# A change to a kernel

A Trainium2 kernel in raw Bass. Each change is traced through the code before it is run; then its result is given, and at the end why.

## The inputs

The reference program's inputs, by name, type and shape:

~~~text
x: float32 [8, 128, 256]
ctx_2048: float32 [8, 128, 256]
mask_BxSxS2_ff0: float32 [8, 128, 128]
mask_BxS2_bk0: bool [8, 128]
g_xattn: float32 [4]
g_ffn: float32 [4]
L0_xattn_ssm_kernel: float32 [16, 256]
L0_xattn_D: float32 [16]
L0_ffn_router_w: float32 [32, 256]
L0_ffn_e_bias: float32 [32]
L0_ffn_W_gate: float32 [32, 256, 128]
L0_ffn_W_up: float32 [32, 256, 128]
L0_ffn_W_down: float32 [32, 128, 256]
L0_ffn_shared_gate: float32 [256, 256]
L0_ffn_shared_up: float32 [256, 256]
L0_ffn_shared_down: float32 [256, 256]
L1_xattn_Wq: float32 [256, 256]
L1_xattn_bq: float32 [256]
L1_xattn_Wkv: float32 [256, 512]
L1_xattn_bkv: float32 [512]
L1_xattn_Wp: float32 [256, 256]
L1_xattn_bp: float32 [256]
L1_ffn_router_w: float32 [16, 256]
L1_ffn_router_bias: float32 [16]
L1_ffn_Wu: float32 [16, 256, 128]
L1_ffn_Wg: float32 [16, 256, 128]
L1_ffn_Wd: float32 [16, 128, 256]
L1_ffn_Su: float32 [1, 256, 256]
L1_ffn_Sg: float32 [1, 256, 256]
L1_ffn_Sd: float32 [1, 256, 256]
L2_xattn_Wq: float32 [256, 256]
L2_xattn_bq: float32 [256]
L2_xattn_Wk: float32 [256, 256]
L2_xattn_bk: float32 [256]
L2_xattn_Wv: float32 [256, 256]
L2_xattn_bv: float32 [256]
L2_ffn_gate_w: float32 [1024, 256]
L2_ffn_gate_b: float32 [1024]
L2_ffn_val_w: float32 [1024, 256]
L2_ffn_val_b: float32 [1024]
L2_ffn_out_w: float32 [256, 1024]
L2_ffn_out_b: float32 [256]
L3_ffn_Wg: float32 [256, 8]
L3_ffn_w1: float32 [8, 256, 1024]
L3_ffn_w2: float32 [8, 1024, 256]
~~~

## The kernel

This version passes the check below. Parts that the changes do not touch are left out, as marked.

~~~python
from contextlib import ExitStack
import concourse.bass as bass
from concourse import mybir
P = 128
NT = 8
T = P * NT
D = 256
DC = D // P
LN_EPS = 1e-5
MAGIC = 12582912.0
F32 = mybir.dt.float32
BF16 = mybir.dt.bfloat16
# ... lines 13 to 20 left out
class Chain:
    def __init__(self, eng, sem):
        self.eng, self.sem, self.n = eng, sem, 0
    def mark(self, ins):
        self.n += 1
        return ins.then_inc(self.sem, 1)
    def wait(self):
        self.eng.wait_ge(self.sem, self.n)
    def step(self, ins):
        self.mark(ins)
        self.wait()
def build(nc, A, out):
    ctx = ExitStack()
    sems = {}
    def sem(name):
        if name not in sems:
            sems[name] = ctx.enter_context(nc.semaphore(name))
        return sems[name]
    def sb(name, shape, dt=F32):
        return ctx.enter_context(nc.sbuf_tensor(name, shape, dt))
    with ctx:
        psum = ctx.enter_context(nc.psum_tensor("psum", [P, 8 * 512], F32))
        bank = [psum[:, i * 512:(i + 1) * 512] for i in range(8)]
        x = sb("x", [P, NT, D])
        xn = sb("xn", [P, NT, D])
        xnT = sb("xnT", [P, DC, T])
        ctok = sb("ctok", [P, NT, D])
        cT = sb("cT", [P, DC, T])
# ... lines 49 to 56 left out
        mv = sb("mv", [P, NT, 2])
        std = sb("std", [P, NT])
        rstd = sb("rstd", [P, NT])
        newt = sb("newt", [P, NT])
        var_eps = sb("var_eps", [P, NT])
        both = sb("both", [P, ARENA + WRING])
        arena = both[:, 0:ARENA]
        wring = both[:, ARENA:ARENA + WRING]
        class Region:
            def __init__(self, buf, size):
                self.buf, self.at, self.size = buf, 0, size
# ... lines 68 to 98 left out
        def merge_stats(seq):
            if unmerged:
                seq.wait()
            for t in unmerged:
                seq.mark(nc.vector.bn_aggr(mv[:, t, :], stats[:, t, :]))
            unmerged.clear()
        def tile_stats(seq, tiles):
            merge_stats(seq)
# ... lines 107 to 138 stand in the diff
        def transpose_T(pe, src, blocks, before_tile=None):
            for half in range(2):
                for t in range(4):
                    if before_tile:
                        before_tile(half * 4 + t)
                    for c in range(DC):
                        last = nc.tensor.transpose(bank[2 * half + c][:, t * P:(t + 1) * P],
                                                   src[:, half * 4 + t, c * P:(c + 1) * P], ident[:])
# ... lines 147 to 153 stand in the diff
        cTr = r.f32(DC, T)
        flip = r.f32(P)
# ... lines 156 to 162 left out
        def l0x_sync(sp):
            sp.dma_start(ctok[:], A["ctx"].rearrange("b s d -> s b d")).then_inc(sem("ctx_loaded"), 16)
# ... lines 165 to 170 left out
        def l0x_scalar(act):
# ... lines 172 to 175 left out
            evacuate_T(act, cT, sem("cT_blocks"), sem("cT_ready"), 0)
# ... lines 177 to 208 left out
        def l0x_tensor(pe):
            pe.wait_ge(sem("ident_ready"), 3)
            pe.wait_ge(sem("ctx_loaded"), 16)
            transpose_T(pe, ctok, sem("cT_blocks"))
# ... lines 213 to 218 left out
            pe.wait_ge(sem("xnT_ready"), 4)
# ... lines 220 to 236 left out
        def l0x_vector(dve, seq):
            ln_vector(dve, seq, 0)
            dve.wait_ge(sem("xnT_ready"), 4)
            for h in range(H0):
# ... lines 241 to 244 left out
                for c in range(DC):
                    q = xnT[:, c, :].rearrange("p (b s) -> p b s", b=NT)[:, :, h * HD0:(h + 1) * HD0]
# ... lines 247 to 254 left out
            dve.wait_ge(sem("tg_ready"), 1)
            for t in range(0, NT, 2):
# ... lines 257 to 262 stand in the diff
                                                        x[:, t:t + 2, :].rearrange("p a d -> p (a d)"),
                                                        ALU.mult, ALU.add))
            seq.wait()
            tile_stats(seq, (NT - 2, NT - 1))
        def added_up(before, **counts):
            return {what: before.get(what, 0) + n for what, n in counts.items()}
        class Moe:
            BIG = 8192.0
            def __init__(self, name, E, K, C, gate, rows_buf, r, stores, earlier=None):
                self.name, self.E, self.K, self.C, self.gate = name, E, K, C, gate
                self.slots = E * C
                self.y_done = 16 * stores
                self.before = earlier.totals() if earlier else {}
                self.blocks = self.slots // P
                self.part = 4 * ((self.blocks + 11) // 12)
                assert self.slots % P == 0
                self.x_dram = nc.dram_tensor(f"{name}_x_dram", [self.slots + K * T, D], F32)
                self.y_dram = nc.dram_tensor(f"{name}_y_dram", [self.slots, D], F32)
                self.rows = rows_buf
                self.rowsT = r.f32(DC, self.slots)
                self.weight = r.f32(NT, E)
                self.sel = r.f32(NT, E)
                self.selb = r.bf16(NT, E)
                self.keep = r.f32(NT, E)
                self.code = r.f32(NT, E)
                self.wkeep = r.f32(NT, E)
                self.code8 = r.f32(NT, 8)
                self.kcode = r.f32(NT, K)
                self.kept = r.f32(NT, K)
                self.slot = r.f32(NT, K)
                self.idx_f = r.f32(NT, K)
                self.match = r.f32(NT, K, E)
                self.kweight = r.f32(NT, K)
                self.gathered = r.f32(8, D)
                self.code_base = sb(f"{name}_code_base", [P, E])
                self.spare = sb(f"{name}_spare", [P, NT, K])
                self.idx_to = sb(f"{name}_idx_to", [P, NT, K], I32)
                self.idx_from = sb(f"{name}_idx_from", [P, NT, K], I32)
            def sem(self, what):
                return sem(f"moe_{what}")
            def wait(self, eng, what, n):
                eng.wait_ge(self.sem(what), n + self.before.get(what, 0))
# ... lines 305 to 309 left out
            def clear_rows(self, sp):
                sp.wait_ge(sem("small_consts"), 1)
                sp.dma_start(self.x_dram[0:self.slots, :].rearrange("(g p) d -> p g d", p=P),
                             bcast(zeros[:], 1, self.blocks)).then_inc(self.sem("cleared"), 16)
# ... lines 314 to 318 left out
            def positions_tensor(self, pe, ps):
                E = self.E
# ... lines 321 to 328 left out
            def slots_vector(self, dve, seq, ps):
                E, K = self.E, self.K
# ... lines 331 to 351 left out
            def scatter_gpsimd(self, pool):
                self.wait(pool, "idx_ready", 2)
                self.wait(pool, "cleared", 16)
                for t in range(NT):
                    for k in range(self.K):
                        nc.gpsimd.indirect_dma_start(
                            out=self.x_dram[:, :], out_offset=bass.IndirectOffsetOnAxis(ap=self.idx_to[:, t, k:k + 1], axis=0),
                            in_=xn[:, t, :], in_offset=None).then_inc(self.sem("scattered"), 16)
            def load_rows_sync(self, sp):
                self.wait(sp, "scattered", 16 * NT * self.K)
                rows = self.x_dram[0:self.slots, :].rearrange("(g p) d -> p g d", p=P)
                for n in range(3):
                    some = slice(self.part * n, min(self.part * (n + 1), self.blocks))
                    sp.dma_start(self.rows[:, some, :], rows[:, some, :]).then_inc(self.sem(f"part{n}_loaded"), 16)
            def rows_tensor(self, pe):
                n = 0
                for g0 in range(0, self.blocks, 4):
                    self.wait(pe, f"part{g0 // self.part}_loaded", 16)
# ... lines 370 to 416 left out
        class Dense:
            def __init__(self, name, n, gate, w, loaded, hid, scratch, scale=None, earlier=0, ends=False):
                self.name, self.n, self.gate, self.w, self.loaded = name, n, gate, w, loaded
                self.hid, self.scratch, self.scale, self.earlier = hid, scratch, scale, earlier
                self.ends = ends
            def sem(self, what):
                return sem(f"dense_{what}")
            def wait(self, eng, what, n):
                per_chunk = 4 if what in ("down_done", "x_added") else 2
                eng.wait_ge(self.sem(what), n + per_chunk * self.earlier)
# ... lines 427 to 451 left out
            def tensor(self, pe):
                for m in range(self.n + 1):
                    if m < self.n:
                        self.up_tensor(pe, m)
                    if m:
                        self.down_tensor(pe, m - 1)
# ... lines 458 to 465 left out
            def vector(self, dve, seq):
# ... lines 467 to 474 left out
                def down(m):
                    for v in range(4 * m, 4 * m + 4):
# ... lines 477 to 488 left out
                        else:
                            for i in range(2):
                                ins = nc.vector.scalar_tensor_tensor(x[:, t + i, :], bank[4 + v % 4][:, i * D:(i + 1) * D],
# ... lines 492 to 509 left out
        before = sb("before", [P, P], BF16)
# ... lines 511 to 566 left out
        def l0f_gpsimd2(pool):
            moe0.scatter_gpsimd(pool)
# ... lines 569 to 577 stand in the diff
            last.then_inc(sem("router0_done"), 1)
            moe0.positions_tensor(pe, bank[5])
# ... lines 580 to 638 left out
        def l0f_vector(dve, seq):
# ... lines 640 to 672 left out
            moe0.wait(dve, "rowsT_ready", (moe0.blocks + 3) // 4 * DC)
# ... lines 674 to 708 left out
        wq2 = sb("wq2", [P, DC, D])
# ... lines 710 to 760 left out
        def l1x_sync(sp):
            sp.wait_ge(sem("small_consts"), 4)
            for dst, src in ((wq2[:], A["l1_wq"].rearrange("(c p) n -> p c n", p=P)),
# ... lines 764 to 769 left out
                sp.dma_start(dst, src).then_inc(sem("l1x_loaded"), 16)
# ... lines 771 to 796 left out
        def turned2(eng, n):
            if turned_by_tensor(n):
                eng.wait_ge(sem("rT2_by_scalar"), tensor_turns(n + 1))
            else:
                by_dma = sum(not turned_by_tensor(m) for m in range(n % RSLOTS2, n + 1, RSLOTS2))
                eng.wait_ge(sem(f"rT2_ready{n % RSLOTS2}"), 16 * by_dma)
# ... lines 803 to 808 left out
        def pair_copied(eng, n):
            eng.wait_ge(sem("qkT2_ready"), n + 1)
            if n >= H2 // 2:
                eng.wait_ge(sem("qT2_ready"), n + 1 - H2 // 2)
        def l1x_values_tensor(pe):
            pe.wait_ge(sem("l1x_loaded"), L1X_LOADS)
            for f in range(DC):
                for half in range(2):
                    for c in range(DC):
                        last = nc.tensor.matmul(bank[2 * f + half], wkv2[:, c, D + f * P:D + (f + 1) * P],
                                                cT[:, c, half * 512:(half + 1) * 512], start=(c == 0), stop=(c == DC - 1))
# ... lines 820 to 827 stand in the diff
                    if t % 2:
                        last.then_inc(sem("qk2_done"), 1)
            def turn_pairs(src, numbers):
                for n in numbers:
                    if n >= 4:
                        pair_copied(pe, n - 4)
                    for t in range(NT):
                        last = nc.tensor.transpose(bf(4 + n % 4)[:, t * P:(t + 1) * P],
                                                   src[:, t, 2 * (n % 8):2 * (n % 8) + 2, :].rearrange("p a b -> p (a b)"), identb[:])
                    last.then_inc(sem("qkT2_blocks"), 1)
            project(4, cT, wkv2[:, :, 0:D])
# ... lines 839 to 846 stand in the diff
                for c in range(DC):
# ... lines 848 to 872 left out
            def values(n):
# ... lines 874 to 878 left out
                dst = bank[6][:, (h % GH2 * NT + t) * HD2:(h % GH2 * NT + t + 1) * HD2]
# ... lines 880 to 897 left out
            for t in range(NT):
                ps = bank[4 + t // 2][:, t % 2 * D:(t % 2 + 1) * D]
# ... lines 900 to 953 left out
        def l1x_values_vector(dve, seq):
# ... lines 955 to 961 left out
            nc.vector.tensor_scalar(vi2, vT2, MAGIC, None, ALU.subtract).then_inc(sem("vi2_ready"), 1)
        def take2(dve, seq, j, dst, first, n, banks=4):
# ... lines 964 to 975 left out
        def times2(src, by):
            v3 = src.rearrange("p t (h d) -> p (t h) d", h=H2)
            return nc.vector.tensor_tensor(v3, v3, bcast(by, 2, HD2), ALU.mult)
        def round2(src):
            flat = src.rearrange("p t d -> p (t d)")
            return nc.vector.tensor_scalar(flat, flat, MAGIC, MAGIC, ALU.add, ALU.subtract)
        def combine0_vector(dve, seq):
            k3 = kf2.rearrange("p t (h d) -> p (t h) d", h=H2)
            ka = ka2.rearrange("p t h r -> p (t h) r")
            def part(i):
                dve.wait_ge(sem("ka2_high"), i + 1)
                dve.wait_ge(sem("kd2_ready"), i + 1)
                return nc.vector.tensor_tensor(k3 if i == 0 else ka[:, :, 2 * HD2:3 * HD2], k3,
                                               ka[:, :, i * HD2:(i + 1) * HD2], ALU.subtract)
            meanwhile = (
                (2, lambda: seq.mark(nc.vector.memset(ka[:, :, 3 * HD2:ROWS], 0.0))),
                (4, lambda: take2(dve, seq, 1, kf2, 4, 0)),
                (8, lambda: steps2(seq, kf2, amk2, sk2, isk2, 1.0)),
                (13, lambda: seq.step(times2(kf2, isk2))),
# ... lines 995 to 1001 stand in the diff
                step()
                done = n
            moe0.combine_vector(dve, done, seq=seq)
        def l1x_vector(dve, seq):
            ln_vector(dve, seq, 2)
            for half in range(2):
                four, some = slice(4 * half, 4 * half + 4), slice(4 * half * H2, (4 * half + 4) * H2)
                qf = qf2[:, four, :]
# ... lines 1010 to 1013 left out
                nc.vector.tensor_copy(qa2[:, four, :, 0:3 * HD2].rearrange("p t h (a d) -> p (t h) a d", a=3),
# ... lines 1015 to 1025 left out
            def scale_out(g):
                dve.wait_ge(sem("e2_ready"), GH2 * NT * (g + 1))
                seq.step(nc.vector.reciprocal(rz2[:, g * GH2:(g + 1) * GH2, :], zs2[:, g * GH2:(g + 1) * GH2, :]))
# ... lines 1029 to 1041 left out
            scale_out(H2 // GH2 - 1)
            for b in range(4):
# ... lines 1044 to 1049 stand in the diff
                                                        ALU.mult, ALU.add))
            seq.wait()
            tile_stats(seq, (NT - 2, NT - 1))
        def small_softmax_vector(dve, seq, n, E, ps, shifted, probs, mx, total):
            dve.wait_ge(sem("router_logits"), n)
            lg = ps[:, 0:NT * E].rearrange("p (t e) -> p t e", t=NT)
            seq.step(nc.vector.tensor_reduce(mx, lg, AX.X, ALU.max))
            nc.vector.tensor_tensor(shifted, lg, bcast(mx, 2, E), ALU.subtract).then_inc(sem("router_shifted"), 1)
            dve.wait_ge(sem("router_exp"), n)
            seq.step(nc.vector.tensor_reduce(total, probs, AX.X, ALU.add))
            seq.step(nc.vector.reciprocal(total, total))
            seq.step(nc.vector.tensor_tensor(probs, probs, bcast(total, 2, E), ALU.mult))
# ... lines 1062 to 1069 stand in the diff
            last.then_inc(sem("router_logits"), 1)
        E3, K3, WN3 = 16, 2, 768
        rw3 = sb("rw3", [P, DC, E3])
        rbias3 = sb("rbias3", [P, E3])
        W3_AT = ARENA + 13 * WN3 - E3 * WN3
        w3 = both[:, W3_AT:W3_AT + E3 * WN3]
# ... lines 1076 to 1081 left out
        probs3 = r.f32(NT, E3)
        shifted3 = r.f32(NT, E3)
        mx3 = r.f32(NT)
        total3 = r.f32(NT)
        val3 = r.f32(NT, E3 + 8)
        top3 = r.f32(NT, 8)
        rep3 = r.f32(NT, E3 + 8)
        sel3 = r.f32(NT, E3)
# ... lines 1090 to 1110 left out
        class Grouped:
            PARTS = ((0, 3), (3, 15), (15, NB3))
            def __init__(self, earlier):
                self.before = earlier.totals()
                self.x_dram = nc.dram_tensor("grouped_x_dram", [NB3 * P, D], F32)
                self.y_dram = nc.dram_tensor("grouped_y_dram", [NB3 * P, D], F32)
            def sem(self, what):
                return sem(f"moe_{what}")
            def wait(self, eng, what, n):
                eng.wait_ge(self.sem(what), n + self.before.get(what, 0))
# ... lines 1121 to 1125 left out
        def block_wait(eng, what, n):
            eng.wait_ge(sem(f"block_{what}"), E0 + n)
        def l1f_sync(sp):
            sp.wait_ge(sem("small_loaded"), 16 * 3)
            sp.dma_start(rw3[:], A["l1_router"].rearrange("(c p) e -> p c e", p=P)).then_inc(sem("small_loaded"), 16)
            sp.dma_start(rbias3[:], A["l1_rbias"].rearrange("(o n) -> o n", o=1).to_broadcast([P, E3])).then_inc(sem("small_loaded"), 16)
        def l1f_sync2(sp):
# ... lines 1133 to 1135 left out
            for n in range(H2 * NT):
                if not turned_by_tensor(n):
                    l1x_turn_sync(sp, n)
                if n % 8 == 3:
                    some = slice(n // 8 * 2, min(n // 8 * 2 + 2, NB3))
# ... lines 1141 to 1144 left out
            for m in range(2):
                sp.dma_start(sh3[:, m, :], A["l1_experts"][E3 + m]).then_inc(sem("shared3_loaded"), 16)
            moe3.wait(sp, "scattered", 16 * NT * K3)
            for n, (lo, hi) in enumerate(moe3.PARTS):
                sp.dma_start(rows3[:, lo:hi, :], rows[:, lo:hi, :]).then_inc(moe3.sem(f"part{n}_loaded"), 16)
            for b in range(NB3):
                block_wait(sp, "y_ready", b + 1)
# ... lines 1152 to 1160 stand in the diff
            nc.tensor.matmul(ps[:, 0:NT * E3], before[:], selb3.rearrange("p t e -> p (t e)"),
                             start=True, stop=False, skip_group_check=True)
            for j in range(NT):
                last = nc.tensor.matmul(ps[:, (j + 1) * E3:(NT + 1) * E3], onesb[:], bcast(selb3[:, j, :], 1, NT - j),
# ... lines 1165 to 1171 left out
            starts = [pe.value_load(w3_offset[0:1, b:b + 1], min_val=0, max_val=(E3 - 1) * WN3) for b in range(NB3)]
            pe.wait_ge(sem("w3_loaded"), 16 * E3)
            def turn_rows(b):
                for n, (lo, hi) in enumerate(moe3.PARTS):
                    if b == lo:
                        moe3.wait(pe, f"part{n}_loaded", 16)
# ... lines 1178 to 1235 left out
        def l1f_vector(dve, seq):
# ... lines 1237 to 1251 left out
            count = bank[5][:, NT * E3:(NT + 1) * E3]
            first, second = scan3[:, 0, :], scan3[:, 1, :]
            seq.step(nc.vector.tensor_scalar(first[:, 8:], count, 63.5, 1.0 / P, ALU.add, ALU.mult))
            seq.step(nc.vector.tensor_scalar(first[:, 8:], first[:, 8:], MAGIC, MAGIC, ALU.add, ALU.subtract))
            for shift in (1, 2, 4, 8):
                seq.step(nc.vector.tensor_tensor(second[:, 8:], first[:, 8:], first[:, 8 - shift:8 + E3 - shift], ALU.add))
                first, second = second, first
            seq.step(nc.vector.tensor_scalar(base3, first[:, 7:7 + E3], -float(P), Moe.BIG, ALU.mult, ALU.add))
            seq.step(nc.vector.scalar_tensor_tensor(code3, pos, -1.0, bcast(base3, 1, NT), ALU.mult, ALU.add))
            seq.step(nc.vector.tensor_tensor(code3, code3, sel3, ALU.mult))
            for t in range(NT):
                seq.mark(nc.vector.max(code3_8[:, t, :], code3[:, t, :]))
# ... lines 1264 to 1267 left out
            seq.step(nc.vector.tensor_tensor(ended3[0:1], bcast(first[0:1, 8:], 1, NB3), bcast(block_no[:], 2, E3), ALU.is_le))
            seq.step(nc.vector.tensor_reduce(owner3[0:1], ended3[0:1], AX.X, ALU.add))
            nc.vector.tensor_scalar(w3_offset[:], owner3[0:1], E3 - 1.0, float(WN3), ALU.min, ALU.mult).then_inc(sem("map3_ready"), 1)
            seq.step(nc.vector.tensor_tensor(match3, bcast(code3, 2, K3), bcast(kcode3, 3, E3), ALU.is_equal))
# ... lines 1272 to 1277 stand in the diff
                    if b >= 2:
                        block_wait(dve, "h_turned", b - 1)
# ... lines 1280 to 1290 left out
            for n in range(NT * K3):
# ... lines 1292 to 1295 left out
                nc.vector.scalar_tensor_tensor(x[:, t, :], rows3[:, n, :], kweight3[:, t, k:k + 1], x[:, t, :],
                                               ALU.mult, ALU.add).then_inc(moe3.sem("added"), 1)
# ... lines 1298 to 1305 stand in the diff
            for t in range(NT):
                for k in range(K3):
                    nc.gpsimd.indirect_dma_start(
                        out=moe3.x_dram[:, :], out_offset=bass.IndirectOffsetOnAxis(ap=idx3[:, t, k:k + 1], axis=0),
                        in_=xn[:, t, :], in_offset=None).then_inc(moe3.sem("scattered"), 16)
# ... lines 1311 to 1318 left out
        wx4 = SH0[:].rearrange("p m n -> p (m n)").rearrange("p (j c n) -> p j c n", j=3, c=DC)
        bqk4 = sb("bqk4", [P, 2, DC])
        HID = 4 * D
# ... lines 1322 to 1329 left out
        biasT5 = r.bf16(2, HID)
# ... lines 1331 to 1336 left out
        qT4 = r.f32(DC, T)
        kT4 = r.f32(DC, T)
        v4 = r.f32(NT, D)
# ... lines 1340 to 1342 left out
        nmax4 = r.f32(NT)
        sum4 = r.f32(NT)
# ... lines 1345 to 1359 stand in the diff
                    if b % 4 == 3:
                        last.then_inc(self.sem("scores_done"), 1)
                for b in range(NT):
                    self.wait(pe, "p_ready", b + 1)
                    last = nc.tensor.transpose(bank[6 + b // 4][:, b % 4 * P:(b % 4 + 1) * P], p4[:, b, :], ident[:])
                    if b % 4 == 3:
                        last.then_inc(self.sem("p_blocks"), 1)
                for b in range(NT):
                    self.wait(pe, "pT_ready", b // 4 + 1)
                    nc.tensor.matmul(bank[b // 2][:, b % 2 * D:(b % 2 + 1) * D], pT4[:, b, :], self.v[:, b, :],
                                     start=True, stop=True).then_inc(self.sem("out_done"), 1)
# ... lines 1371 to 1378 left out
            def vector(self, dve, seq, mask, offset=None, valid=None):
                for i in range(2):
                    four = slice(4 * i, 4 * i + 4)
                    self.wait(dve, "scores_done", i + 1)
                    seq.step(nc.vector.scalar_tensor_tensor(s4[:, four, :], bank[4 + i].rearrange("p (b k) -> p b k", b=4), D ** -0.5,
                                                            mask[:, four, :], ALU.mult, ALU.add if offset is None else ALU.mult))
                    if offset is not None:
                        seq.step(nc.vector.tensor_tensor(s4[:, four, :], s4[:, four, :], offset[:, four, :], ALU.add))
                    nc.vector.tensor_reduce(nmax4[:, four], s4[:, four, :], AX.X, ALU.max, negate=True).then_inc(self.sem("nmax_ready"), 1)
                self.wait(dve, "p_ready", NT)
                seq.step(nc.vector.reciprocal(coef4, sum4))
                seq.step(nc.vector.tensor_scalar(coef4, coef4, tg[:, self.gate:self.gate + 1], None, ALU.mult))
                if valid is not None:
                    seq.step(nc.vector.tensor_tensor(coef4, coef4, valid, ALU.mult))
                for b in range(NT):
# ... lines 1394 to 1406 stand in the diff
                             (mask6u, A["mask6"].rearrange("(o b) k -> o (b k)", o=1).to_broadcast([P, NT * P])),
                             (bqk4[:, 0, :], A["l2_bq"]), (bqk4[:, 1, :], A["l2_bk"]),
                             (bv4[0:1, :], A["l2_bv"].rearrange("(o n) -> o n", o=1))):
                sp.dma_start(dst, src).then_inc(sem("l2x_loaded"), 16)
        def l2x_sync2(sp):
            shared0.wait(sp, "down_done", 8)
            for j, name in enumerate(("l2_wq", "l2_wk", "l2_wv")):
                sp.dma_start(wx4[:, j], A[name].rearrange("(c p) n -> p c n", p=P)).then_inc(sem("l2x_loaded"), 16)
# ... lines 1415 to 1432 stand in the diff
                    last = nc.tensor.matmul(ps, xnT[:, c, t * P:(t + 1) * P], wx4[:, 2, c, :], start=False, stop=(c == DC - 1))
                if t % 2:
                    last.then_inc(sem("v4_done"), 1)
            pe.wait_ge(sem("qk4_ready"), 8)
            pe.wait_ge(sem("v4_ready"), 4)
            attn4.tensor(pe)
# ... lines 1439 to 1449 stand in the diff
                nc.scalar.copy(v4[:, 2 * b:2 * b + 2, :].rearrange("p t d -> p (t d)"), bank[b]).then_inc(sem("v4_ready"), 1)
            attn4.scalar(act)
        def l2x_vector(dve, seq):
# ... lines 1453 to 1455 left out
            attn4.vector(dve, seq, mask4)
# ... lines 1457 to 1473 left out
        invT5 = r.bf16(T)
# ... lines 1475 to 1487 left out
        def l2f_bias_sync(sp):
# ... lines 1489 to 1495 stand in the diff
            sp.wait_ge(sem("l2f_bias_loaded"), 16 * 6)
            for j in range(2):
                for a in range(PARTS5):
                    row = ROWS5 * j + PARTS5 * a
                    sp.dma_start(biasT5[row:row + PARTS5, j, :], bias5_dram[:, j, :]).then_inc(sem("l2f_bias_loaded"), 16)
        BIAS5_LOADS = 16 * 12
        def split3(seq, part, left, src):
            seq.step(nc.vector.tensor_copy(part(0), src))
            seq.step(nc.vector.tensor_tensor(left, src, part(0), ALU.subtract))
            seq.step(nc.vector.tensor_copy(part(1), left))
            seq.step(nc.vector.tensor_tensor(left, left, part(1), ALU.subtract))
# ... lines 1507 to 1514 stand in the diff
            for j, name in enumerate(("l2_gate_w", "l2_val_w", "l2_out_w")):
# ... lines 1516 to 1528 left out
        def ternary_vector(dve, seq):
            dve.wait_ge(sem("gam5_ready"), 1)
            for j in range(3):
                seq.mark(nc.vector.tensor_scalar(w5[:, j, :], w5[:, j, :], igam5[:, j:j + 1], 1.0, ALU.mult, ALU.min))
# ... lines 1533 to 1536 left out
            for j in range(3):
                nc.vector.tensor_scalar(w5q[:, j, :], w5[:, j, :], MAGIC, None, ALU.subtract).then_inc(sem("w5q_ready"), 1)
# ... lines 1539 to 1589 left out
        def l2f_scalar(act):
            ln_scalar(act, 5)
            for n in range(2):
# ... lines 1593 to 1598 stand in the diff
                    act.wait_ge(sem("up5_done"), 2 * t + 1)
                    if t >= 2:
# ... lines 1601 to 1612 left out
        def gam_vector(dve, seq):
            dve.wait_ge(sem("wsum_done"), 1)
            seq.step(nc.vector.tensor_scalar(gam5[:], bank[0][:, 0:3], 1.0 / (D * HID), 1e-5, ALU.mult, ALU.max))
# ... lines 1616 to 1624 stand in the diff
                seq.step(nc.vector.reciprocal(igx5[:, four], gx5[:, four]))
                for t in range(4 * half, 4 * half + 4):
                    seq.mark(nc.vector.tensor_scalar(xn[:, t, :], xn[:, t, :], igx5[:, t:t + 1], MAGIC, ALU.mult, ALU.add))
                seq.wait()
                nc.vector.tensor_scalar(xq5[:, four, :], xn[:, four, :], MAGIC, None, ALU.subtract).then_inc(sem("xq5_ready"), 1)
            for j in range(2):
                seq.mark(nc.vector.tensor_scalar(sx5[:, j, :], gx5, gam5[:, j:j + 1], None, ALU.mult))
            for j in range(2):
                seq.mark(nc.vector.tensor_scalar(inv5_f[:, :, j], igx5, igam5[:, j:j + 1], None, ALU.mult))
# ... lines 1634 to 1638 left out
            def hidden(t):
# ... lines 1640 to 1649 left out
                seq.step(nc.vector.reciprocal(igh5[:, i:i + 1], gh5[:, i:i + 1]))
                seq.mark(nc.vector.tensor_scalar(so5[:, t % 4:t % 4 + 1], gh5[:, i:i + 1], gam5[:, 2:3], None, ALU.mult))
# ... lines 1652 to 1657 left out
            def output_end(t):
                dve.wait_ge(sem("y5_ready"), t + 1)
                seq.mark(nc.vector.scalar_tensor_tensor(x[:, t, :], y5[:, t % 2, :], tg[:, 6:7], x[:, t, :], ALU.mult, ALU.add))
            dve.wait_ge(sem("l2f_bias_loaded"), BIAS5_LOADS)
            for t in range(NT + 3):
                if t < NT:
                    hidden(t)
                if t >= 3:
                    output(t - 3)
# ... lines 1667 to 1685 stand in the diff
        def l3x_vector(dve, seq):
            ln_vector(dve, seq, 6)
            dve.wait_ge(sem("mask6_steps"), 2)
            seq.step(nc.vector.tensor_reduce(valid6, mask6, AX.X, ALU.max))
            attn6.vector(dve, seq, mask6, off6, valid6)
        E7, K7, C7, FF7 = 8, 2, 320, 1024
        FC7 = FF7 // P
        JT7 = [(0, P), (P, P), (2 * P, C7 - 2 * P)]
        rw7 = sb("rw7", [P, DC, E7])
# ... lines 1695 to 1697 left out
        moe7 = Moe("moe7", E7, K7, C7, 7, r.f32(E7 * C7 // P, D), r, 0, earlier=moe3)
        probs7 = r.f32(NT, E7)
        shifted7 = r.f32(NT, E7)
        mx7 = r.f32(NT)
        total7 = r.f32(NT)
        val7 = r.f32(NT, E7 + 8)
        top7 = r.f32(NT, 8)
        rep7 = r.f32(NT, E7 + 8)
        h7 = r.f32(2, FC7, C7)
        y7 = r.f32(2, 3, D)
        def l3f_sync(sp):
            sp.wait_ge(sem("small_loaded"), 16 * 5)
            sp.dma_start(rw7[:], A["l3_router"].rearrange("(c p) e -> p c e", p=P)).then_inc(sem("small_loaded"), 16)
            moe7.clear_rows(sp)
        def l3f_sync2(sp):
# ... lines 1713 to 1716 left out
            with sp.Fori(1, E7 // 2) as it:
                for i in range(2):
                    sp.wait_ge(sem("down7_done"), (it - 1) * 6 + 3 * i + 3)
                    sp.dma_start(w7[:, i, :], A["l3_experts"][bass.ds(it * 2 + i, 1)].rearrange("o p n -> p (o n)"))\
# ... lines 1721 to 1729 stand in the diff
                for i in range(2):
                    pe.wait_ge(sem(f"w7_loaded{i}"), (it + 1) * 16)
# ... lines 1732 to 1739 left out
                for i in range(2):
                    pe.wait_ge(sem("h7_ready"), (it * 2 + i + 1) * FC7)
                    for j, (lo, n) in enumerate(JT7):
# ... lines 1743 to 1780 left out
        def l3f_gpsimd2(pool):
# ... lines 1782 to 1790 left out
            for i in range(2):
                pool.wait_ge(sem(f"y7_stored{i}"), 32 * (E7 // 2))
# ... lines 1793 to 1795 left out
        def _(sp):
# ... lines 1797 to 1809 left out
            for half in range(2):
                tiles = slice(half * NT // 2, (half + 1) * NT // 2)
                sp.wait_ge(sem("x_final"), half + 1)
                sp.dma_start(out[tiles].rearrange("b s d -> s b d"), x[:, tiles, :]).then_inc(sem("out_stored"), 16)
            sp.wait_ge(sem("out_stored"), 32)
        @block.gpsimd
# ... lines 1816 to 1827 stand in the diff
            l0x_scalar(act)
            l0f_scalar(act)
# ... lines 1830 to 1904 left out
~~~

## The check

Each version is built for the chip and then run in the instruction-level simulator with its race detector on. The run must end, and the outputs must be finite and agree with the reference within bounds. A version can fail by a data race, a semaphore race, a deadlock, NaN or inf, wrong values, a read of memory that it has not written, or a refusal by the build. The simulator fills memory that was never written with NaN and refuses most reads of bytes that still belong to an earlier tile.

## Change 1, to the kernel above

~~~diff
--- before.py
+++ after.py
@@ -107,32 +107,59 @@
             for t in tiles:
                 seq.mark(nc.vector.bn_stats(stats[:, t, :], x[:, t, :]))
             unmerged.extend(tiles)
+        POOL_XN = (1, 3, 5, 6, 7)
+        def xn_ready(eng, k, t):
+            if t >= 4 or k not in POOL_XN:
+                eng.wait_ge(sem("xn_ready"), NT * k - 4 * sum(j < k for j in POOL_XN) + t + 1 - 4 * (k in POOL_XN))
+            else:
+                eng.wait_ge(sem("xn_by_pool"), 4 * POOL_XN.index(k) + t + 1)
+        def ln_begin(dve, seq, half):
+            four = slice(4 * half, 4 * half + 4)
+            merge_stats(seq)
+            seq.wait()
+            nc.vector.tensor_scalar(var_eps[:, four], mv[:, four, 1], LN_EPS, None, ALU.add).then_inc(sem("var_ready"), 1)
+        def ln_finish(dve, seq, k, half):
+            four = slice(4 * half, 4 * half + 4)
+            dve.wait_ge(sem("std_ready"), 2 * k + half + 1)
+            seq.step(nc.vector.reciprocal(rstd[:, four], std[:, four]))
+            seq.step(nc.vector.scalar_tensor_tensor(newt[:, four], rstd[:, four], -0.5, rstd[:, four], ALU.mult, ALU.mult))
+            seq.step(nc.vector.tensor_tensor(newt[:, four], newt[:, four], var_eps[:, four], ALU.mult))
+            root = nc.vector.scalar_tensor_tensor(rstd[:, four], newt[:, four], 1.5, rstd[:, four], ALU.add, ALU.mult)
+            if half == 0 and k in POOL_XN:
+                root.then_inc(sem("rstd_ready"), 1)
+                return
+            seq.step(root)
+            for t in range(4 * half, 4 * half + 4):
+                nc.vector.tensor_scalar(xn[:, t, :], x[:, t, :], mv[:, t, 0:1], rstd[:, t:t + 1],
+                                        ALU.subtract, ALU.mult).then_inc(sem("xn_ready"), 1)
+        def ln_gpsimd(pool, k):
+            pool.wait_ge(sem("rstd_ready"), POOL_XN.index(k) + 1)
+            for t in range(4):
+                nc.gpsimd.tensor_scalar(xn[:, t, :], x[:, t, :], mv[:, t, 0:1], rstd[:, t:t + 1],
+                                        ALU.subtract, ALU.mult).then_inc(sem("xn_by_pool"), 1)
         def ln_vector(dve, seq, k):
             if k == 0:
                 dve.wait_ge(sem("x_loaded"), 16)
-                tile_stats(seq, range(NT))
-            merge_stats(seq)
-            seq.wait()
-            nc.vector.tensor_scalar(var_eps[:], mv[:, :, 1], LN_EPS, None, ALU.add).then_inc(sem("var_ready"), 1)
-            dve.wait_ge(sem("std_ready"), k + 1)
-            seq.step(nc.vector.reciprocal(rstd[:], std[:]))
-            seq.step(nc.vector.scalar_tensor_tensor(newt[:], rstd[:], -0.5, rstd[:], ALU.mult, ALU.mult))
-            seq.step(nc.vector.tensor_tensor(newt[:], newt[:], var_eps[:], ALU.mult))
-            seq.step(nc.vector.scalar_tensor_tensor(rstd[:], newt[:], 1.5, rstd[:], ALU.add, ALU.mult))
-            for t in range(NT):
-                nc.vector.tensor_scalar(xn[:, t, :], x[:, t, :], mv[:, t, 0:1], rstd[:, t:t + 1],
-                                        ALU.subtract, ALU.mult).then_inc(sem("xn_ready"), 1)
+                tile_stats(seq, range(4))
+                ln_begin(dve, seq, 0)
+                tile_stats(seq, range(4, NT))
+                ln_finish(dve, seq, 0, 0)
+            ln_begin(dve, seq, 1)
+            ln_finish(dve, seq, k, 1)
         def ln_scalar(act, k, meanwhile=None):
-            act.wait_ge(sem("var_ready"), k + 1)
-            nc.scalar.activation(std[:], var_eps[:], ACT.Sqrt).then_inc(sem("std_ready"), 1)
-            if meanwhile:
-                meanwhile()
-            if k != 5:
-                evacuate_T(act, xnT, sem("xnT_blocks"), sem("xnT_ready"), turned(k))
+            for half in range(2):
+                act.wait_ge(sem("var_ready"), 2 * k + half + 1)
+                four = slice(4 * half, 4 * half + 4)
+                nc.scalar.activation(std[:, four], var_eps[:, four], ACT.Sqrt).then_inc(sem("std_ready"), 1)
+                if half and meanwhile:
+                    meanwhile()
+                if k != 5 and not (meanwhile and half == 0):
+                    for h in range(half + 1) if meanwhile else (half,):
+                        evacuate_T(act, xnT, sem("xnT_blocks"), sem("xnT_ready"), turned(k), h)
         def turned(k):
             return k if k < 5 else k - 1
-        def evacuate_T(act, dst, blocks, ready, k):
-            for half in range(2):
+        def evacuate_T(act, dst, blocks, ready, k, only=None):
+            for half in range(2) if only is None else (only,):
                 for c in range(DC):
                     act.wait_ge(blocks, 4 * k + 2 * half + c + 1)
                     nc.scalar.copy(dst[:, c, half * 512:(half + 1) * 512], bank[2 * half + c][:]).then_inc(ready, 1)
@@ -147,7 +174,7 @@
                         if t == 3:
                             last.then_inc(blocks, 1)
         def ln_tensor(pe, k):
-            transpose_T(pe, xn, sem("xnT_blocks"), lambda t: pe.wait_ge(sem("xn_ready"), NT * k + t + 1))
+            transpose_T(pe, xn, sem("xnT_blocks"), lambda t: xn_ready(pe, k, t))
         H0, HD0, L = 16, 8, D
         r = Region(arena, ARENA)
         toep = r.f32(H0, L)
@@ -257,6 +284,10 @@
                 if t:
                     seq.wait()
                     tile_stats(seq, (t - 2, t - 1))
+                if t == 4:
+                    ln_begin(dve, seq, 0)
+                if t == 6:
+                    ln_finish(dve, seq, 1, 0)
                 dve.wait_ge(sem("conv_out"), t + 2)
                 seq.mark(nc.vector.scalar_tensor_tensor(x[:, t:t + 2, :].rearrange("p a d -> p (a d)"),
                                                         bank[4 + t // 2][:], tg[:, 0:1],
@@ -569,9 +600,10 @@
             moe0.gather_gpsimd(pool)
         def l0f_tensor(pe):
             ln_tensor(pe, 1)
-            pe.wait_ge(sem("xnT_ready"), 8)
             pe.wait_ge(sem("small_loaded"), 16 * 3)
             for t in range(NT):
+                if t % 4 == 0:
+                    pe.wait_ge(sem("xnT_ready"), 4 + t // 2 + 2)
                 for c in range(DC):
                     last = nc.tensor.matmul(bank[4][:, t * E0:(t + 1) * E0], xnT[:, c, t * P:(t + 1) * P], rw0[:, c, :],
                                             start=(c == 0), stop=(c == DC - 1))
@@ -820,8 +852,10 @@
                     last.then_inc(sem("v2_done"), 1)
             pe.wait_ge(sem("vf2_ready"), 4)
         def l1x_tensor(pe):
-            def project(first, src, w):
+            def project(first, src, w, halves=False):
                 for t in range(NT):
+                    if halves and t % 4 == 0:
+                        pe.wait_ge(sem("xnT_ready"), 8 + t // 2 + 2)
                     for c in range(DC):
                         last = nc.tensor.matmul(bank[first + t // 2][:, t % 2 * D:(t % 2 + 1) * D], src[:, c, t * P:(t + 1) * P],
                                                 w[:, c, :], start=(c == 0), stop=(c == DC - 1))
@@ -839,8 +873,7 @@
             pe.wait_ge(sem("ka2_ready"), 1)
             turn_pairs(ka2, range(4))
             ln_tensor(pe, 2)
-            pe.wait_ge(sem("xnT_ready"), 12)
-            project(0, xnT, wq2[:])
+            project(0, xnT, wq2[:], True)
             turn_pairs(ka2, range(4, H2 // 2))
             pe.wait_ge(sem("qkf2_ready"), 8)
             for t in range(NT):
@@ -995,7 +1028,9 @@
                 (16, lambda: seq.step(round2(kf2))),
                 (19, lambda: times2(kf2, sk2).then_inc(sem("kd2_ready"), 1)),
                 (24, lambda: part(0).then_inc(sem("kd2_ready"), 1)),
-                (29, lambda: part(1).then_inc(sem("ka2_ready"), 1)))
+                (29, lambda: part(1).then_inc(sem("ka2_ready"), 1)),
+                (30, lambda: ln_begin(dve, seq, 0)),
+                (31, lambda: ln_finish(dve, seq, 2, 0)))
             done = 0
             for n, step in meanwhile:
                 moe0.combine_vector(dve, done, n, seq)
@@ -1044,6 +1079,10 @@
                 if b:
                     seq.wait()
                     tile_stats(seq, (2 * b - 2, 2 * b - 1))
+                if b == 2:
+                    ln_begin(dve, seq, 0)
+                if b == 3:
+                    ln_finish(dve, seq, 3, 0)
                 dve.wait_ge(sem("proj2_done"), b + 1)
                 seq.mark(nc.vector.scalar_tensor_tensor(x[:, 2 * b:2 * b + 2, :].rearrange("p a d -> p (a d)"), bank[4 + b],
                                                         tg[:, 1:2], x[:, 2 * b:2 * b + 2, :].rearrange("p a d -> p (a d)"),
@@ -1062,8 +1101,10 @@
         def small_softmax_scalar(act, n, shifted, probs):
             act.wait_ge(sem("router_shifted"), n)
             nc.scalar.activation(probs, shifted, ACT.Exp).then_inc(sem("router_exp"), 1)
-        def router_tensor(pe, E, w, ps):
+        def router_tensor(pe, E, w, ps, k):
             for t in range(NT):
+                if t % 4 == 0:
+                    pe.wait_ge(sem("xnT_ready"), 4 * turned(k) + t // 2 + 2)
                 for c in range(DC):
                     last = nc.tensor.matmul(ps[:, t * E:(t + 1) * E], xnT[:, c, t * P:(t + 1) * P], w[:, c, :],
                                             start=(c == 0), stop=(c == DC - 1))
@@ -1152,9 +1193,8 @@
                 sp.dma_start(moe3.y_dram[b * P:(b + 1) * P, :], y3[:, b, :]).then_inc(moe3.sem("y_stored"), 16)
         def l1f_tensor(pe):
             ln_tensor(pe, 3)
-            pe.wait_ge(sem("xnT_ready"), 16)
             pe.wait_ge(sem("small_loaded"), 16 * 5)
-            router_tensor(pe, E3, rw3, bank[6])
+            router_tensor(pe, E3, rw3, bank[6], 3)
             shared3.up_tensor(pe, 0)
             ps = bank[5]
             moe3.wait(pe, "sel_ready", 1)
@@ -1272,6 +1312,7 @@
             seq.step(nc.vector.tensor_tensor(match3, match3, bcast(weight3, 2, K3), ALU.mult))
             seq.step(nc.vector.tensor_reduce(kweight3, match3, AX.X, ALU.add))
             shared3.vector(dve, seq)
+            bias5_vector(dve, seq)
             for b in range(NB3 + 2):
                 if b < NB3:
                     block_wait(dve, "silu_done", b + 1)
@@ -1298,8 +1339,12 @@
                 if k:
                     moe3.wait(dve, "added", n + 1)
                     tile_stats(seq, (t,))
-            gam_vector(dve, seq)
-            bias5_vector(dve, seq)
+                if n == 1:
+                    gam_vector(dve, seq)
+                if n == 8:
+                    ln_begin(dve, seq, 0)
+                if n == 9:
+                    ln_finish(dve, seq, 4, 0)
         def l1f_gpsimd(pool):
             moe3.wait(pool, "idx_ready", 1)
             moe3.wait(pool, "cleared", 16 * 16)
@@ -1345,15 +1390,18 @@
         coef4 = r.f32(NT)
         valid6 = r.f32(NT)
         class Attention:
-            def __init__(self, name, gate, q, k, v, earlier):
+            def __init__(self, name, gate, q, k, v, earlier, norm):
                 self.name, self.gate, self.q, self.k, self.v, self.earlier = name, gate, q, k, v, earlier
+                self.norm = norm
             def sem(self, what):
                 return sem(f"attn_{what}")
             def wait(self, eng, what, n):
                 per_run = NT if what in ("p_ready", "out_done") else 2
                 eng.wait_ge(self.sem(what), n + per_run * self.earlier)
-            def tensor(self, pe):
+            def tensor(self, pe, halves=None):
                 for b in range(NT):
+                    if halves is not None and b % 4 == 0:
+                        pe.wait_ge(sem("xnT_ready"), halves + b // 2 + 2)
                     for c in range(DC):
                         last = nc.tensor.matmul(bank[4 + b // 4][:, b % 4 * P:(b % 4 + 1) * P], self.q[:, c, b * P:(b + 1) * P],
                                                 self.k[:, c, b * P:(b + 1) * P], start=(c == 0), stop=(c == DC - 1))
@@ -1394,13 +1442,17 @@
                     if b and b % 2 == 0:
                         seq.wait()
                         tile_stats(seq, (b - 2, b - 1))
+                    if b == 4:
+                        ln_begin(dve, seq, 0)
+                    if b == 6:
+                        ln_finish(dve, seq, self.norm, 0)
                     self.wait(dve, "out_done", b // 2 * 2 + 2)
                     seq.mark(nc.vector.scalar_tensor_tensor(x[:, b, :], bank[b // 2][:, b % 2 * D:(b % 2 + 1) * D], coef4[:, b:b + 1],
                                                             x[:, b, :], ALU.mult, ALU.add))
                 seq.wait()
                 tile_stats(seq, (NT - 2, NT - 1))
-        attn4 = Attention("attn4", 2, qT4, kT4, v4, 0)
-        attn6 = Attention("attn6", 3, xnT[:], cT[:], ctok[:], 1)
+        attn4 = Attention("attn4", 2, qT4, kT4, v4, 0, 5)
+        attn6 = Attention("attn6", 3, xnT[:], cT[:], ctok[:], 1, 7)
         def l2x_sync(sp):
             block_wait(sp, "y_ready", NB3)
             for dst, src in ((mask4, A["mask4"].rearrange("b q k -> q b k")),
@@ -1415,18 +1467,18 @@
         L2X_LOADS = 16 * 8
         def l2x_tensor(pe):
             ln_tensor(pe, 4)
-            pe.wait_ge(sem("xnT_ready"), 20)
             pe.wait_ge(sem("l2x_loaded"), L2X_LOADS)
-            for j in range(2):
-                for f in range(DC):
-                    for half in range(2):
+            for half in range(2):
+                pe.wait_ge(sem("xnT_ready"), 16 + 2 * half + 2)
+                for j in range(2):
+                    for f in range(DC):
                         for c in range(DC):
-                            last = nc.tensor.matmul(bank[4 * j + 2 * f + half], wx4[:, j, c, f * P:(f + 1) * P],
+                            last = nc.tensor.matmul(bank[4 - 4 * half + 2 * j + f], wx4[:, j, c, f * P:(f + 1) * P],
                                                     xnT[:, c, half * 512:(half + 1) * 512], start=(c == 0), stop=(c == DC - 1))
                         last.then_inc(sem("qk4_done"), 1)
             for t in range(NT):
                 if t % 2 == 0:
-                    pe.wait_ge(sem("qk4_ready"), t // 2 + 1)
+                    pe.wait_ge(sem("qk4_ready"), 5 + t // 2)
                 ps = bank[t // 2][:, t % 2 * D:(t % 2 + 1) * D]
                 nc.tensor.matmul(ps, first_row[:], bv4[:], start=True, stop=False)
                 for c in range(DC):
@@ -1439,11 +1491,11 @@
         def l2x_scalar(act):
             ln_scalar(act, 4)
             act.wait_ge(sem("l2x_loaded"), L2X_LOADS)
-            for j, dst in enumerate((qT4, kT4)):
-                for f in range(DC):
-                    for half in range(2):
-                        act.wait_ge(sem("qk4_done"), 4 * j + 2 * f + half + 1)
-                        nc.scalar.activation(dst[:, f, half * 512:(half + 1) * 512], bank[4 * j + 2 * f + half], ACT.Identity,
+            for half in range(2):
+                for j, dst in enumerate((qT4, kT4)):
+                    for f in range(DC):
+                        act.wait_ge(sem("qk4_done"), 4 * half + 2 * j + f + 1)
+                        nc.scalar.activation(dst[:, f, half * 512:(half + 1) * 512], bank[4 - 4 * half + 2 * j + f], ACT.Identity,
                                              bias=bqk4[:, j, f:f + 1]).then_inc(sem("qk4_ready"), 1)
             for b in range(4):
                 act.wait_ge(sem("v4_done"), b + 1)
@@ -1489,7 +1541,7 @@
             for j in range(2):
                 sp.dma_start(bias5[:, j, :], A[("l2_gate_b", "l2_val_b")[j]].rearrange("(p n) -> p n", p=P)).then_inc(sem("l2f_bias_loaded"), 16)
         def l2f_sync(sp):
-            sp.wait_ge(sem("bias5_split"), 2)
+            sp.wait_ge(sem("bias5_split"), 3)
             for i in range(PARTS5):
                 sp.dma_start(bias5_dram[i].rearrange("j (p n) -> p j n", p=P), bias5_parts[:, i]).then_inc(sem("l2f_bias_loaded"), 16)
             sp.dma_start(bout5, A["l2_out_b"].rearrange("(o n) -> o n", o=1).to_broadcast([P, D])).then_inc(sem("l2f_bias_loaded"), 16)
@@ -1507,8 +1559,6 @@
             return nc.vector.tensor_copy(part(2), left)
         def bias5_vector(dve, seq):
             dve.wait_ge(sem("l2f_bias_loaded"), 32)
-            seq.mark(nc.vector.memset(invT5, 0.0))
-            nc.vector.memset(biasT5, 0.0).then_inc(sem("bias5_split"), 1)
             split3(seq, lambda i: bias5_parts[:, i], bias5_left[:], bias5[:]).then_inc(sem("bias5_split"), 1)
         def l2f_sync2(sp):
             block_wait(sp, "y_ready", NB3)
@@ -1593,6 +1643,7 @@
                 act.wait_ge(sem("xqT5_blocks"), n + 1)
                 nc.scalar.copy(xqT5[:, :, n * 512:(n + 1) * 512], bf(n).rearrange("p (c t) -> p c t", c=DC)).then_inc(sem("xqT5_ready"), 1)
             act.wait_ge(sem("xqT5_blocks"), 3)
+            act.wait_ge(sem("bias5_split"), 3)
             nc.scalar.copy(invT5[0:2 * ROWS5, :], bf(2)[0:2 * ROWS5, :]).then_inc(sem("xqT5_ready"), 1)
             for t in range(NT + 2):
                 if t < NT:
@@ -1616,9 +1667,9 @@
             nc.vector.reciprocal(igam5[:], gam5[:]).then_inc(sem("gam5_ready"), 1)
         def l2f_vector(dve, seq):
             ln_vector(dve, seq, 5)
-            dve.wait_ge(sem("xn_ready"), NT * 6)
             dve.wait_ge(sem("gam5_ready"), 1)
             for half in range(2):
+                xn_ready(dve, 5, 4 * half + 3)
                 four = slice(4 * half, 4 * half + 4)
                 seq.step(nc.vector.tensor_reduce(gx5[:, four], xn[:, four, :], AX.X, ALU.max, apply_absolute_value=True))
                 seq.step(nc.vector.tensor_scalar(gx5[:, four], gx5[:, four], 1e-5, 1.0 / 127.0, ALU.max, ALU.mult))
@@ -1667,19 +1718,24 @@
                 if t >= 4:
                     seq.wait()
                     tile_stats(seq, (t - 4,))
+                if t == 7:
+                    ln_begin(dve, seq, 0)
+                if t == 8:
+                    ln_finish(dve, seq, 6, 0)
                 if t >= 3:
                     output_end(t - 3)
             seq.wait()
             tile_stats(seq, (NT - 1,))
         def l3x_gpsimd(pool):
+            nc.gpsimd.memset(invT5, 0.0).then_inc(sem("bias5_split"), 1)
+            nc.gpsimd.memset(biasT5, 0.0).then_inc(sem("bias5_split"), 1)
             pool.wait_ge(sem("l2x_loaded"), L2X_LOADS)
             nc.gpsimd.tensor_copy(mask6.rearrange("p b k -> p (b k)"), mask6u).then_inc(sem("mask6_steps"), 1)
             pool.wait_ge(sem("mask6_steps"), 1)
             nc.gpsimd.tensor_scalar(off6, mask6, -1.0, 1e30, ALU.add, ALU.mult).then_inc(sem("mask6_steps"), 1)
         def l3x_tensor(pe):
             ln_tensor(pe, 6)
-            pe.wait_ge(sem("xnT_ready"), 24)
-            attn6.tensor(pe)
+            attn6.tensor(pe, 20)
         def l3x_scalar(act):
             ln_scalar(act, 6)
             attn6.scalar(act)
@@ -1721,9 +1777,8 @@
                       .then_inc(sem(f"w7_loaded{i}"), 16)
         def l3f_tensor(pe):
             ln_tensor(pe, 7)
-            pe.wait_ge(sem("xnT_ready"), 28)
             pe.wait_ge(sem("small_loaded"), 16 * 6)
-            router_tensor(pe, E7, rw7, bank[4])
+            router_tensor(pe, E7, rw7, bank[4], 7)
             moe7.positions_tensor(pe, bank[5])
             moe7.rows_tensor(pe)
             with pe.Fori(0, E7 // 2) as it:
@@ -1816,12 +1871,16 @@
         def _(pool):
             l0x_gpsimd(pool)
             l0f_gpsimd(pool)
+            ln_gpsimd(pool, 1)
             l0f_gpsimd2(pool)
             l1x_gpsimd(pool)
             l1x_rounds_gpsimd(pool)
+            ln_gpsimd(pool, 3)
             l1f_gpsimd(pool)
             l3x_gpsimd(pool)
             l3f_gpsimd(pool)
+            for k in (5, 6, 7):
+                ln_gpsimd(pool, k)
             l3f_gpsimd2(pool)
         @block.scalar
         def _(act):
~~~

### Trace

1. Hunks in diff order.
- LN core: adds `POOL_XN`, `xn_ready`, `ln_begin`, `ln_finish`, `ln_gpsimd`; splits `ln_vector`, `ln_scalar`, `evacuate_T` into halves (`var_ready`, `std_ready`, new `rstd_ready`, `xn_by_pool`; banks 0-3).
- `ln_tensor`: waits through `xn_ready`.
- l0x loop: begin at t=4, finish at t=6 (k=1).
- `l0f_tensor`: half waits on `xnT_ready`, bank 4.
- `project`: half waits, banks 0-3; its call changes.
- `combine0_vector`: steps 30 and 31 (k=2).
- l1x end: b=2, b=3 (k=3).
- `router_tensor`: argument k; `l1f_tensor` drops its full wait.
- `bias5_vector` moves before the block loop; `gam_vector` to n=1; k=4 begin/finish at n=8, 9.
- `Attention`: `norm`, `halves`; begin/finish at b=4, 6 (k=5, 7).
- l2x: half-major order, banks renumbered.
- `bias5_split` becomes 3; the invT5/biasT5 memsets move to Pool; Act gains a wait.
- `l2f_vector`: waits per half; k=6 at t=7, 8.
- `l3x_tensor`, `l3f_tensor`: half waits. Pool block: `ln_gpsimd` calls.

2. Counts of `xn_ready`. DVE increments: k0 8, k1 4, k2 8, k3 4, k4 8, k5 4, k6 4, k7 4. For k=0, t=0 the wait is 1. For k=1, t=4: 8-0+5-4=9, and 8 came before: right. For k=2, t=0: 16-4+1=13, and 12 came before: right. For k=5, t=7: 40-8+8-4=36, and the sum through k=5 is 36. For k=7, t=7: 56-16+8-4=44, the sum of all. `xn_by_pool` for k=7, t=3: 4*4+4=20, equal to 5 runs of 4. Closed.

3. `var_ready` and `std_ready`: two per k. DVE waits `2 * k + half + 1`, Act the same. Does each half 0 occur once? k=0 in `ln_vector`, 1 in l0x, 2 in combine0, 3 in l1x, 4 in l1f, 5 and 7 in attention, 6 in l2f. Each follows the half 1 of its predecessor in DVE order.

4. Are tiles 0-3 complete at each `ln_begin(…, 0)`? l0x t=4: `tile_stats(2,3)` just ran and `merge_stats` merges them. l1x b=2: stats of 2, 3. l1f n=8: tile 3 was stated at n=7. Attention b=4: stats 2, 3. l2f t=7: stats of t-4=3. Combine0 n=30: its item order is left out, but the existing steps run to 29, which fits 32 items of which tiles 0-3 are the first 16. Each `seq.wait()` inside `ln_begin` covers the `bn_aggr` marks before `var_eps` is written.

5. Does Pool race DVE? `root.then_inc(sem("rstd_ready"), 1)` comes after stepped instructions, so mv, x tiles 0-3 and rstd are complete when Pool starts. Meanwhile DVE writes x, mv, rstd and newt only for tiles 4-7. The next write to x tiles 0-3 needs a PE result, and PE has waited on all `xn_by_pool` in `ln_tensor`; for k=5 DVE itself waits through `xn_ready(dve, 5, 3)`, value 12. The Pool operands are SBUF fp32 with `[P,1]` scalars; the Trainium skill's bar on GpSimd touching PSUM is not met here. Is old xn still being read? Scatters for k=1 and k=3 precede the combine loads that DVE waits on; k=2's readers are PE transposes, ordered before k=3 by the projection results.

6. PSUM under early transposes. Half 0 writes banks 0, 1 only. k=7: DVE reads `bank[b // 2]`; at b=6 the `seq.wait()` covers b=0..5, so banks 0-2 are read before `rstd_ready`. Half 1 writes banks 2, 3 only after `xn_ready(7, 4)`, past all reads. k=1 and k=3: DVE reads banks 4-7, untouched by transposes. k=4: `gam_vector` reads bank 0 at n=1, before n=9. k=5 uses `xq5`, made after `ln_vector`. k=6: the banks of output tiles 6 and 7 are in lines left out; no printed line shows a clash.

7. Half waits on `xnT_ready`. `ln_tensor` waits for all eight tiles before any consumer runs, so DVE reads of banks 4-7 remain ordered; only Act evacuation is partial. `project`: 10 releases banks 0, 1 (t=0..3), 12 releases banks 2, 3. `l0f_tensor`: 6, 8. Router k=3: 14, 16; k=7: 24+2, 24+4. attn6: 22, 24. All match `4 * turned(k)`.

8. l2x. Half 0 waits 18 and writes banks 4+2j+f, 4..7; half 1 waits 20 and writes 0..3, all evacuated. Act waits `4 * half + 2 * j + f + 1` in the same order. V tile t writes bank t//2 and waits `5 + t // 2`: Act's evacuation of bank m in half 1 is number 4+m+1. The scores in banks 4, 5 follow `qk4_ready` 8. Closed.

9. Can the new DVE waits form a cycle? With no `meanwhile`, Act after half 0 evacuates banks 0, 1, needing PE transposes of tiles 0-3, which need DVE or Pool half 0 only. DVE then waits `std_ready` 2k+2, supplied after that. With `meanwhile`, evacuation stays after half 1, as the loop `range(half + 1)` gives. At k=6, DVE at t=8 waits for Act to finish `l2f_scalar`; its t=9 trip is partly left out, but hidden(7) is already issued at t=7 and output(5) before the wait. `gam_vector` at n=1: `wsum_done` preceded ln_tensor(4) in the old order too, but its inputs are partly unseen.

10. Pool order: `ln_gpsimd(1)` follows `l0f_gpsimd`; (3) follows the rounds; (5, 6, 7) follow `l3f_gpsimd` and precede `l3f_gpsimd2`. The scatter of moe0 is in `l0f_gpsimd2`, after the LN. The bodies of `l0f_gpsimd` and `l3f_gpsimd` are left out.

11. Bias. `bias5_split` total: two Pool, one DVE = 3, and both waits ask for 3, so no partial count can be met by a wrong increment. Act's write to invT5 and the DMAs into biasT5 follow both memsets. `bias5_vector` now waits for `l2f_bias_loaded` 32 before the block loop; if SP issues those loads after `block_wait(sp, "y_ready", b + 1)`, it hangs. The SP order is left out; `l2f_bias_sync` itself has no wait and is split from `l2f_sync`, which fits an early issue. Likewise, whether the Pool memsets alias something DVE still reads in the l1f combine rests on unseen region offsets.

12. Weighing. Printed counts, banks and orders all agree. The riskiest new access is Pool's reading of x, mv and rstd for tiles 0-3 while DVE continues; it is closed by `root.then_inc(sem("rstd_ready"), 1)` before it and the PE waits on `xn_by_pool` after it. Leftover risks are the arena placement of invT5/biasT5 (race), and the SP position of the bias loads (hang). The forecast is a pass.

Verdict before the run: it passes the check (chance of passing: 73 in 100).

### Result

The version passed the check.

## Why change 1 passed

A near version failed with a data race:

~~~text
RaceCondition: Single-core race (core 0)
READ(both) without proper synchronization with prior op WRITE(both) which is DVE instruction #786, but this READ is only synchronized with DVE instructions through #784.
Prior Instruction I-10112 : DVE Memset out=[dt.uint32@both_set+22784:[[35840, 128], [1, 1024]]] mode=Const constant=0  update:S[bias5_split]++1
Current Instruction I-6924 :  PE Matmult out=[dt.float32@psum_set:[[4096, 128], [1, 256]]] in=[dt.float32@both_set:R[PE_tmp_6922][[35840, 128], [256, 2], [1, 128]], dt.float32@both_set+19519:[[35840, 128], [1, 128]]] start_tensor_calc=True stop_tensor_calc=False tile_size=(128, 128) tile_position=(0, 0) 
~~~

From that version to this one (the hunks that bear on the fault; 2 others are left out):

~~~diff
--- before.py
+++ after.py
@@ -1542,5 +1542,5 @@
                 sp.dma_start(bias5[:, j, :], A[("l2_gate_b", "l2_val_b")[j]].rearrange("(p n) -> p n", p=P)).then_inc(sem("l2f_bias_loaded"), 16)
         def l2f_sync(sp):
-            sp.wait_ge(sem("bias5_split"), 2)
+            sp.wait_ge(sem("bias5_split"), 3)
             for i in range(PARTS5):
                 sp.dma_start(bias5_dram[i].rearrange("j (p n) -> p j n", p=P), bias5_parts[:, i]).then_inc(sem("l2f_bias_loaded"), 16)
@@ -1560,6 +1560,4 @@
         def bias5_vector(dve, seq):
             dve.wait_ge(sem("l2f_bias_loaded"), 32)
-            seq.mark(nc.vector.memset(invT5, 0.0))
-            nc.vector.memset(biasT5, 0.0).then_inc(sem("bias5_split"), 1)
             split3(seq, lambda i: bias5_parts[:, i], bias5_left[:], bias5[:]).then_inc(sem("bias5_split"), 1)
         def l2f_sync2(sp):
@@ -1646,4 +1644,5 @@
                 nc.scalar.copy(xqT5[:, :, n * 512:(n + 1) * 512], bf(n).rearrange("p (c t) -> p c t", c=DC)).then_inc(sem("xqT5_ready"), 1)
             act.wait_ge(sem("xqT5_blocks"), 3)
+            act.wait_ge(sem("bias5_split"), 3)
             nc.scalar.copy(invT5[0:2 * ROWS5, :], bf(2)[0:2 * ROWS5, :]).then_inc(sem("xqT5_ready"), 1)
             for t in range(NT + 2):
@@ -1729,4 +1728,6 @@
             tile_stats(seq, (NT - 1,))
         def l3x_gpsimd(pool):
+            nc.gpsimd.memset(invT5, 0.0).then_inc(sem("bias5_split"), 1)
+            nc.gpsimd.memset(biasT5, 0.0).then_inc(sem("bias5_split"), 1)
             pool.wait_ge(sem("l2x_loaded"), L2X_LOADS)
             nc.gpsimd.tensor_copy(mask6.rearrange("p b k -> p (b k)"), mask6u).then_inc(sem("mask6_steps"), 1)
~~~

The delicate place is clearing `biasT5` after `bias5_vector` moved ahead of the expert block loop. `W3_AT = ARENA + 13 * WN3 - E3 * WN3` equals `ARENA - 2304`, so the 12288 words of `w3` begin inside the arena, where `biasT5` is allocated too.

In the near version that early call held `nc.vector.memset(biasT5, 0.0)`. The message shows it: a DVE Memset of 1024 uint32, exactly `r.bf16(2, HID)`, updating `bias5_split`. The racing PE Matmult reads `both` through a register, as expert weights are addressed from `starts`; that it is an expert matmul is likely. PE was synchronized only through DVE #784, not #786.

Here `bias5_vector` keeps only `split3`. Both memsets open `l3x_gpsimd`, which Pool runs after `l1f_gpsimd`; the tail of that function, presumably the gathers behind the stored expert outputs, is left out. In the kernel before the change, the memsets stood after the whole combine loop in `l1f_vector`, which protected them.

The later users moved with them: SP waits `bias5_split` 3 before its bias DMAs, and Act waits 3 before `nc.scalar.copy(invT5[0:2 * ROWS5, :]`. Two Pool increments and one DVE increment make exactly 3. The deciding rule, that a write and a read of the same bytes need ordering, comes from the message.

The trace in hindsight. Step 11 came closest: it counted `bias5_split` to 3 and saw both waits, but looked for a DVE reader in the combine, not PE reading `w3` during the blocks. It called the offsets unseen, though `W3_AT` shows `w3` entering the arena by 2304 words. Step 4 guessed the item count of `combine0_vector`; steps 6, 9, 10 and 11 leaned on left-out lines (the banks of the last outputs, the l2f trips, the Pool bodies, the SP order of the bias loads). In the simulator the pass settles those doubts: no clash, no hang at the `l2f_bias_loaded` wait, and no race from the Pool memsets. None of this was run on a chip.

To carry over. When a helper is moved earlier on its engine, list every buffer it writes, compute which other views of the same backing tensor overlap it (here `w3` and the arena inside `both`), and find what orders the write after each old reader on every engine.
